# A change to a kernel

A Trainium2 kernel in Tile for eight cores. Each change is traced through the code before it is run; then its result is given, and at the end why.

## The inputs

From the reference program:

~~~python
kernel_name = 'mk_adj_preln_d1_adj_r2_b7f4cd'
_drawn_inputs = setup_float32
def setup_float32(seed: int=0):
    np.random.seed(seed)
    _w = jnp.asarray
    def _rec_inputs():
        import jax
        import jax.numpy as jnp
        _gk = jax.random.key(0)
        x = -0.0005207 + 1.001 * jax.random.normal(jax.random.fold_in(_gk, 1), (4096, 128), jnp.float32)
        _a = jax.random.bernoulli(jax.random.fold_in(_gk, 2), 0.00195312, (4096, 4096))
        _a = jnp.logical_or(_a, jnp.swapaxes(_a, -1, -2))
        _a = jnp.logical_or(_a, jnp.eye(4096, dtype=bool))
        _af = _a.astype(jnp.float32)
        adj = _af
        return (x, adj)
    x, adj = _rec_inputs()
    def _L0_gnn_setup():
        import jax, jax.numpy as jnp
        import numpy as np
        N = 4096
        EMB = 128
        EDGE_P = 0.004
        LN_EPS = 1e-05
        def _layernorm(h, g, b):
            mu = jnp.mean(h, axis=-1, keepdims=True)
            var = jnp.mean(jnp.square(h - mu), axis=-1, keepdims=True)
            return (h - mu) * jax.lax.rsqrt(var + LN_EPS) * g + b
        key = jax.random.key(0)
        ks = jax.random.split(key, 10)
        x = jax.random.normal(ks[0], (N, EMB), dtype=jnp.float32)
        adj = (jax.random.uniform(ks[1], (N, N)) < EDGE_P).astype(jnp.float32)
        adj = jnp.fill_diagonal(adj, 1.0, inplace=False)
        s = 1.0 / np.sqrt(EMB)
        W1 = jax.random.normal(ks[2], (EMB, EMB), dtype=jnp.float32) * s
        b1 = jax.random.normal(ks[3], (EMB,), dtype=jnp.float32) * s
        W2 = jax.random.normal(ks[4], (EMB, EMB), dtype=jnp.float32) * s
        b2 = jax.random.normal(ks[5], (EMB,), dtype=jnp.float32) * s
        W3 = jax.random.normal(ks[6], (EMB, EMB), dtype=jnp.float32) * s
        b3 = jax.random.normal(ks[7], (EMB,), dtype=jnp.float32) * s
        ones = jnp.ones((EMB,), jnp.float32)
        zeros = jnp.zeros((EMB,), jnp.float32)
        return {'x': x, 'adj': adj, 'W1': W1, 'b1': b1, 'W2': W2, 'b2': b2, 'W3': W3, 'b3': b3, 'g1': ones, 'be1': zeros, 'g2': ones, 'be2': zeros, 'g3': ones, 'be3': zeros}
    _L0_gnn_all = _L0_gnn_setup()
    _L0_gnn_in = {k: v for k, v in _L0_gnn_all.items() if k in ('W1', 'b1', 'W2', 'b2', 'W3', 'b3', 'g1', 'be1', 'g2', 'be2', 'g3', 'be3')}
    del _L0_gnn_all
    return {'x': x, 'adj': adj, 'L0_gnn_W1': _L0_gnn_in['W1'], 'L0_gnn_b1': _L0_gnn_in['b1'], 'L0_gnn_W2': _L0_gnn_in['W2'], 'L0_gnn_b2': _L0_gnn_in['b2'], 'L0_gnn_W3': _L0_gnn_in['W3'], 'L0_gnn_b3': _L0_gnn_in['b3'], 'L0_gnn_g1': _L0_gnn_in['g1'], 'L0_gnn_be1': _L0_gnn_in['be1'], 'L0_gnn_g2': _L0_gnn_in['g2'], 'L0_gnn_be2': _L0_gnn_in['be2'], 'L0_gnn_g3': _L0_gnn_in['g3'], 'L0_gnn_be3': _L0_gnn_in['be3']}
def setup_float32(seed=0):
    import zlib
    import numpy as np
    out = dict(_drawn_inputs(seed))
    spreads = {'L0_gnn_g1': (1.0, 0.2),
     'L0_gnn_be1': (0.0, 0.1),
     'L0_gnn_g2': (1.0, 0.2),
     'L0_gnn_be2': (0.0, 0.1),
     'L0_gnn_g3': (1.0, 0.2),
     'L0_gnn_be3': (0.0, 0.1)}
    factors = {}
    for name, (base, spread) in spreads.items():
        noise = np.random.default_rng([zlib.crc32(name.encode()), seed]).standard_normal(out[name].shape)
        drawn = base * np.exp(spread * noise) if base else spread * noise
        out[name] = jnp.asarray(drawn.astype(out[name].dtype))
    for name, factor in factors.items():
        out[name] = (out[name] * factor).astype(out[name].dtype)
    return out
def setup_inputs():
    return {k: jnp.asarray(v).astype(jnp.bfloat16) for k, v in setup_float32(0).items()}
~~~

## The kernel

This version passes the check below.

~~~python
import concourse.bass as bass
import concourse.tile as tile
from concourse import mybir
F32 = mybir.dt.float32
BF16 = mybir.dt.bfloat16
ALU = mybir.AluOpType
ACTF = mybir.ActivationFunctionType
R = 8
NB = 4
E = 128
EPS = 1e-5
GROUPS = [list(range(8))]
ON_PE = range(6)
ACT_EVAC = (0, 2, 4, 6, 8, 10, 12, 14)
ENGINES = {mybir.EngineType.PE, mybir.EngineType.DVE, mybir.EngineType.Activation, mybir.EngineType.Pool,
           mybir.EngineType.SP}
CORES = ("core_a", "core_b", "hbm")
def input_shard_spec():
    return {"x": (CORES, None), "adj": (CORES, None)}
def kernel(tc, ins, outs):
    nc = tc.nc
    P = "L0_gnn_"
    ins = {k: (v[:] if len(v.shape) == 1 else v[:, :]) for k, v in ins.items()}
    out = outs[0][:, :]
    adj_v = ins["adj"].rearrange("(b p) c -> b p c", b=NB)
    x_v = ins["x"].rearrange("(b p) e -> p b e", b=NB)
    x_4 = ins["x"].rearrange("(p j) e -> p j e", j=4)
    with tc.sbuf_pool(name="sb", bufs=1) as sb, \
         tc.sbuf_pool(name="adjp", bufs=16) as adjp, \
         tc.psum_pool(name="pst", bufs=3) as pst, \
         tc.psum_pool(name="psa", bufs=1) as psa, \
         tc.psum_pool(name="psm", bufs=1) as psm:
        def S(shape, dt, name):
            return sb.tile(shape, dt, name=name)
        adj_sb = [None] * 16
        junk = [S([128, 1024], BF16, f"junk{i}") for i in range(2)]
        junka = S([128, 1024], BF16, "junka")
        part = S([128, 17], F32, "part")
        x_sb = S([128, NB, E], BF16, "x_sb")
        hold = S([128, 1], BF16, "hold")
        xf = S([128, 4, E], BF16, "xf")
        W = [S([128, E], BF16, f"w{l}") for l in range(3)]
        bb = [S([128, E], BF16, f"bb{l}") for l in range(3)]
        gcol = [S([128, 1], BF16, f"gc{l}") for l in range(2)]
        bcol = [S([128, 1], BF16, f"bc{l}") for l in range(2)]
        grow = [S([128, E], BF16, f"gr{l}") for l in range(3)]
        brow = [S([128, E], BF16, f"br{l}") for l in range(3)]
        def row(name):
            return ins[P + name].unsqueeze(0).to_broadcast([128, E])
        def col(name):
            return ins[P + name].unsqueeze(1)
        recv = [[S([128, R, E], BF16, f"rv{l}_{b}") for b in range(NB)] for l in range(3)]
        fin = [S([64, R, 2, E], BF16, f"fin{b}") for b in range(NB)]
        shared = [t[:] for r_ in recv for t in r_] + [t[:] for t in fin]
        ov = out.rearrange("(r b p q) e -> b p r q e", r=R, b=NB, q=2)
        adjT = [S([128, R * NB, 128], BF16, f"adjT{b}") for b in range(NB)]
        deg4, sqd4, dinv4, epsd4, epsdd4 = [S([128, NB], F32, n) for n in ("deg", "sqd", "dinv", "epsd", "epsdd")]
        deg, sqd, dinv, epsd, epsd2 = [[t[:, b:b + 1] for b in range(NB)] for t in (deg4, sqd4, dinv4, epsd4, epsdd4)]
        res = [None] * NB
        bd = [[None] * NB, [None] * NB]
        bed = [[None] * NB, [None] * NB]
        xo = [None] * NB
        Wf, bf = [None, None], [None, None]
        def lhs(a, r, b):
            return adjT[a][:, NB * r + b, :]
        with tc.collective(replica_groups=GROUPS, shared_outs=shared, sems=9) as cc, \
             tc.manual_schedule(engines=ENGINES):
            def exchange(dst, src, k):
                inc = cc.remote_dma_broadcast_einops(
                    dst, src, remote_sem=cc.sems[k], repeat="R p f -> S p R f")
                cc.wait_inc(cc.sems[k], inc, acquire=[dst])
            wz = S([128, 512], BF16, "wz")
            nc.vector.memset(wz[:], 0.0)
            wp = psa.tile([128, 512], F32, name="wp", tag="acc2")
            def warm_pe(n):
                for _ in range(n):
                    nc.tensor.matmul(wp[:], lhsT=wz[:, :128], rhs=wz[:], start=True, stop=True)
            idb = S([128, 128], BF16, "idb")
            nc.gpsimd.memset(idb[:], 0.0)
            nc.gpsimd.affine_select(out=idb[:], in_=idb[:], compare_op=ALU.not_equal, fill=1.0,
                                    base=0, pattern=[[-1, 128]], channel_multiplier=1)
            b1r = S([128, E], BF16, "b1r")
            nc.gpsimd.memset(b1r[:], 0.0)
            oner = S([128, 128], BF16, "oner")
            nc.gpsimd.memset(oner[:], 1.0)
            ones = S([128, 1], BF16, "ones")
            nc.vector.memset(ones[:], 1.0)
            mhalf = S([128, 1], F32, "mhalf")
            nc.vector.memset(mhalf[:], -0.5)
            epsc = S([128, 1], F32, "epsc")
            nc.vector.memset(epsc[:], EPS)
            def load(k, after=None):
                adj_sb[k] = adjp.tile([128, 1024], BF16, name="adj", tag="adj")
                n = 1
                for h in range(n):
                    w = 1024 // n
                    c0 = k % 4 * 1024 + h * w
                    d = nc.sync.dma_start(out=adj_sb[k][:, h * w:h * w + w], in_=adj_v[k // 4, :, c0:c0 + w])
                    if after is not None:
                        tc.add_manual_dep(d.ins, after.ins.name,
                                          mybir.DependencyInfo(mybir.DependencyClass.Sync, mybir.DependencyReason.DATA),
                                          reason="load behind the broadcast")
                        after = None
            def late_loads():
                for l in range(2):
                    nc.sync.dma_start(out=W[l + 1][:], in_=ins[P + f"W{l+2}"])
                    nc.sync.dma_start(out=gcol[l][:], in_=col(f"g{l+1}"))
                    nc.sync.dma_start(out=bcol[l][:], in_=col(f"be{l+1}"))
                    nc.sync.dma_start(out=bb[l + 1][:], in_=row(f"b{l+2}"))
                for l in range(3):
                    nc.sync.dma_start(out=grow[l][:], in_=row(f"g{l+1}"))
                    nc.sync.dma_start(out=brow[l][:], in_=row(f"be{l+1}"))
                nc.sync.dma_start(out=x_sb[:], in_=x_v)
            warm = S([128, 1], F32, "warm")
            nc.scalar.activation(warm[:], epsc[:], ACTF.Sqrt)
            h0 = S([128, NB, E], BF16, "h0")
            h0t = S([128, 128 * NB], BF16, "h0t")
            st0 = S([128, NB, 6], F32, "st0")
            mv0 = S([128, NB, 2], F32, "mv0")
            rs0 = S([128, NB], F32, "rs0")
            def l0_stats():
                for b in range(NB):
                    nc.vector.bn_stats(st0[:, b, :], xf[:, b, :])
                for b in range(NB):
                    nc.vector.bn_aggr(mv0[:, b, :], st0[:, b, :])
            def l0_sqrt():
                nc.scalar.activation(rs0[:], mv0[:, :, 1], ACTF.Sqrt, bias=epsc[:])
            def l0_norm():
                nc.vector.reciprocal(rs0[:], rs0[:])
                for b in (2, 0, 1, 3):
                    eng = nc.gpsimd if b == 2 else nc.vector
                    eng.tensor_scalar(h0[:, b, :], xf[:, b, :], mv0[:, b, 0:1], rs0[:, b:b + 1],
                                      op0=ALU.subtract, op1=ALU.mult)
            l0p = psa.tile([128, NB, 128], BF16, name="l0t", tag="acc0")
            def l0_t0():
                for b in range(NB):
                    nc.tensor.transpose(l0p[:, b, :], h0[:, b, :], idb[:])
            def l0_t1():
                nc.vector.tensor_scalar(h0t[:].rearrange("k (p j) -> k j p", j=4), l0p[:], 0.0, None, op0=ALU.max)
            h1 = [None] * NB
            def l0_mm():
                pm = psa.tile([128, NB, E], F32, name="l0m", tag="acc3")
                for b in range(NB):
                    nc.tensor.matmul(pm[:, b, :], lhsT=oner[:], rhs=b1r[:], start=True, stop=False)
                    nc.tensor.matmul(pm[:, b, :], lhsT=h0t[:, 128 * b:128 * b + 128], rhs=W[0][:], start=False, stop=True)
                    h1[b] = pm[:, b, :]
            cen = S([128, 128], BF16, "cen")
            G, bcb = [None, None], [None, None]
            def fold_prep(l):
                gcf = S([128, 1], F32, f"gcf{l}")
                nc.vector.tensor_copy(gcf[:], gcol[l][:])
                bcb[l] = S([128, 128], BF16, f"bcb{l}")
                nc.vector.tensor_copy(bcb[l][:], bcol[l][:].to_broadcast([128, 128]))
                G[l] = S([128, E], BF16, f"G{l}")
                nc.vector.tensor_scalar(G[l][:], W[l + 1][:], gcf[:], None, op0=ALU.mult)
            def fold(l):
                pm = pst.tile([128, 2, E], F32, name="pmf", tag="u")
                nc.tensor.matmul(pm[:, 0, :], lhsT=cen[:], rhs=G[l][:], start=True, stop=True)
                nc.tensor.matmul(pm[:, 1, :], lhsT=bcb[l][:], rhs=W[l + 1][:], start=True, stop=True)
                Wf[l] = S([128, E], BF16, f"wf{l}")
                nc.scalar.copy(Wf[l][:], pm[:, 0, :])
                bf[l] = S([128, E], F32, f"bf{l}")
                nc.vector.tensor_tensor(bf[l][:], pm[:, 1, :], bb[l + 1][:], op=ALU.add)
            def mk_bd(l, b):
                bd[l][b] = S([128, E], F32, f"bd{l}_{b}")
                if l:
                    nc.scalar.mul(bd[l][b][:], bf[l][:], dinv[b])
                else:
                    nc.gpsimd.tensor_scalar(bd[l][b][:], bf[l][:], dinv[b], None, op0=ALU.mult)
            def mk_bed(l, b):
                bed[l][b] = S([128, E], F32, f"bed{l}_{b}")
                nc.gpsimd.tensor_scalar(bed[l][b][:], brow[l][:], sqd[b], None, op0=ALU.mult)
            def mk_xo(b):
                xo[b] = S([128, E], F32, f"xo{b}")
                nc.gpsimd.tensor_tensor(xo[b][:], x_sb[:, b, :], brow[2][:], op=ALU.add)
            def rsum(eng, k, lo=0, hi=1024, slot=None):
                acc_ = part[:, k:k + 1] if slot is None else part[:, slot:slot + 1]
                if eng is nc.scalar:
                    nc.scalar.activation(junka[:, lo:hi], adj_sb[k][:, lo:hi], ACTF.Copy, accum_out=acc_)
                else:
                    nc.vector.tensor_scalar(junk[k % 2][:, lo:hi], adj_sb[k][:, lo:hi], 1.0, 0.0, op0=ALU.mult, op1=ALU.add,
                                            accum_out=acc_)
            def padd(i, j):
                nc.vector.tensor_tensor(part[:, i:i + 1], part[:, i:i + 1], part[:, j:j + 1], op=ALU.add)
            def trans(k):
                b, c = divmod(k, 4)
                pt = pst.tile([128, 8, 128], BF16, name="ptr", tag="u")
                for g in range(8):
                    nc.tensor.transpose(pt[:, g, :], adj_sb[k][:, 128 * g:128 * g + 128], idb[:])
                dst = adjT[b][:, 8 * c:8 * c + 8, :]
                return lambda: (nc.scalar.copy if k in ACT_EVAC else nc.vector.tensor_copy)(dst, pt[:])
            pr = psm.tile([128, NB], F32, name="pr")
            def rows(k):
                b, c = divmod(k, 4)
                mine = [j for j in ON_PE if j // 4 == b]
                for g in range(8 * c, 8 * c + 8):
                    nc.tensor.matmul(pr[:, b:b + 1], lhsT=adjT[b][:, g, :], rhs=ones[:],
                                     start=(k == mine[0] and g == 8 * c), stop=(k == mine[-1] and g == 8 * c + 7))
            def degree(b, u, v, w, x=None):
                if x is not None:
                    nc.vector.tensor_tensor(deg[b], w, x, op=ALU.add)
                elif u is None:
                    nc.vector.tensor_copy(deg[b], w)
                else:
                    nc.vector.scalar_tensor_tensor(deg[b], u, v, w, op0=ALU.add, op1=ALU.add)
                if b < 3:
                    nc.gpsimd.tensor_tensor(dinv[b], deg[b], mhalf[:], op=ALU.pow)
                else:
                    nc.scalar.activation(sqd4[:], deg4[:], ACTF.Sqrt)
                    nc.vector.reciprocal(dinv[b], sqd[b])
            def send0(b):
                hs = S([128, E], BF16, f"hs0_{b}")
                i = nc.vector.tensor_scalar(hs[:], h1[b], dinv[b], None, op0=ALU.mult)
                if b == 1:
                    nc.gpsimd.tensor_copy(hold[:], adj_sb[11][:, 0:1])
                exchange(recv[0][b][:], hs[:], b)
                return i
            def make_layer(l):
                acc = [None] * NB
                def agg(a, b, rs=range(R)):
                    if b == 0 and rs[0] == 0:
                        acc[a] = psa.tile([128, E], F32, name=f"acc{a}", tag=f"acc{a}")
                    for r in rs:
                        nc.tensor.matmul(acc[a][:], lhsT=lhs(a, r, b), rhs=recv[l][b][:, r, :],
                                         start=(b == 0 and r == 0), stop=(b == NB - 1 and r == R - 1))
                return acc, agg
            warm_pe(6)
            nc.gpsimd.tensor_scalar(cen[:], idb[:], 1.0 / E, None, op0=ALU.subtract)
            def p(k):
                return part[:, k:k + 1]
            nc.sync.dma_start(out=xf[:], in_=x_4)
            for k in range(10):
                load(k)
                if k == 1:
                    nc.sync.dma_start(out=W[0][:], in_=ins[P + "W1"])
                    nc.sync.dma_start(out=b1r[0:1, :], in_=ins[P + "b1"].unsqueeze(0))
            l0_stats()
            l0_sqrt()
            l0_norm()
            acc, agg = make_layer(0)
            trans(0)()
            evac = trans(1)
            l0_t0()
            evac()
            l0_t1()
            trans(2)()
            rows(0)
            evac = trans(3)
            rows(1)
            l0_mm()
            evac()
            trans(4)()
            rows(2)
            rows(3)
            degree(0, None, None, pr[:, 0:1])
            s0 = send0(0)
            trans(5)()
            load(10, s0)
            for k in range(11, 16):
                load(k)
            late_loads()
            rsum(nc.scalar, 6)
            trans(6)()
            rows(4)
            rsum(nc.vector, 7)
            evac = trans(7)
            rows(5)
            degree(1, pr[:, 1:2], p(6), p(7))
            evac()
            send0(1)
            rsum(nc.scalar, 8)
            trans(8)()
            rsum(nc.vector, 9)
            trans(9)()
            padd(8, 9)
            agg(0, 0)
            agg(1, 0)
            rsum(nc.vector, 10)
            trans(10)()
            rsum(nc.vector, 11)
            evac = trans(11)
            degree(2, p(10), p(8), p(11))
            evac()
            rsum(nc.scalar, 12)
            trans(12)()
            rsum(nc.vector, 13)
            send0(2)
            evac13 = trans(13)
            agg(2, 0)
            rsum(nc.vector, 14)
            nc.vector.scalar_tensor_tensor(p(12), p(12), p(13), p(14), op0=ALU.add, op1=ALU.add)
            rsum(nc.scalar, 15)
            evac14 = trans(14)
            evac15 = trans(15)
            degree(3, None, None, p(12), p(15))
            send0(3)
            evac14()
            evac13()
            fold_prep(0)
            evac15()
            nc.vector.tensor_scalar(epsd4[:], deg4[:], EPS, None, op0=ALU.mult)
            nc.vector.tensor_tensor(epsdd4[:], deg4[:], epsd4[:], op=ALU.mult)
            for b in (3, 0, 1, 2):
                res[b] = S([128, E], F32, f"res0_{b}")
                nc.scalar.mul(res[b][:], h1[b], sqd[b])
            for b in (1, 2):
                for a in range(3):
                    agg(a, b)
            fold(0)
            def epi_y(l, a, acc):
                y[a] = S([128, E], F32 if l == 2 else BF16, f"y{l}_{a}")
                nc.vector.scalar_tensor_tensor(y[a][:], acc[a][:], 0.0, res[a][:], op0=ALU.max, op1=ALU.add)
            def epi_stats(l, a):
                st = S([128, 6], F32, f"st{l+1}_{a}")
                mv[a] = S([128, 2], F32, f"mv{l+1}_{a}")
                rp[a] = S([128, 1], F32, f"rp{l}_{a}")
                nc.vector.bn_stats(st[:], y[a][:])
                return lambda: nc.vector.bn_aggr(mv[a][:], st[:])
            def epi_t(l, a):
                yt[a] = S([128, 128], BF16, f"yt{l}_{a}")
                pt = pst.tile([128, 128], BF16, name="pt", tag="u")
                nc.tensor.transpose(pt[:], y[a][:], idb[:])
                nc.scalar.copy(yt[a][:], pt[:])
                nc.scalar.activation(rp[a][:], mv[a][:, 1:2], ACTF.Sqrt, bias=epsd2[a], scale=deg[a])
            def epi_rcp(a):
                nc.vector.reciprocal(rp[a][:], rp[a][:])
            def epi_mm(l, a):
                pm = pst.tile([128, E], F32, name="pm", tag="u")
                nc.tensor.matmul(pm[:], lhsT=yt[a][:], rhs=Wf[l][:], start=True, stop=True)
                hs = S([128, E], BF16, f"hs{l+1}_{a}")
                nc.vector.scalar_tensor_tensor(hs[:], pm[:], rp[a][:], bd[l][a][:], op0=ALU.mult, op1=ALU.add)
                exchange(recv[l + 1][a][:], hs[:], (1 - l) * NB + a)
            def epi_res(l, a):
                ds = S([128, 1], F32, f"ds{l}_{a}")
                nc.vector.tensor_scalar(ds[:], deg[a], rp[a][:], None, op0=ALU.mult)
                nm = S([128, 1], F32, f"nm{l}_{a}")
                nc.vector.tensor_scalar(nm[:], mv[a][:, 0:1], ds[:], -1.0, op0=ALU.mult, op1=ALU.mult)
                u = S([128, E], F32, f"u{l}_{a}")
                nc.scalar.activation(u[:], y[a][:], ACTF.Identity, bias=nm[:], scale=ds[:])
                t = S([128, E], F32, f"t{l}_{a}")
                nc.gpsimd.tensor_tensor(t[:], u[:], grow[l][:], op=ALU.mult)
                res[a] = S([128, E], F32, f"res{l+1}_{a}")
                nc.gpsimd.tensor_tensor(res[a][:], t[:], bed[l][a][:], op=ALU.add)
            def out_sqrt(a):
                nc.scalar.activation(rp[a][:], mv[a][:, 1:2], ACTF.Sqrt, bias=epsd[a])
            t2 = [S([128, E], F32, f"t2_{a}") for a in range(NB)]
            def out_t(a):
                nc.vector.scalar_tensor_tensor(t2[a][:], y[a][:], mv[a][:, 0:1], grow[2][:],
                                               op0=ALU.subtract, op1=ALU.mult)
            def out_o(a):
                o = S([128, E], BF16, f"o_{a}")
                nc.vector.scalar_tensor_tensor(o[:], t2[a][:], rp[a][:], xo[a][:], op0=ALU.mult, op1=ALU.add)
                n = 2 if a == NB - 1 else 1
                w = 64 // n
                for h in range(n):
                    k = NB + a + h
                    dst = fin[a][w * h:w * h + w, :, :, :]
                    inc = 0
                    for q in range(2):
                        inc += cc.remote_dma_broadcast_einops(
                            dst[:, :, q, :], o[2 * w * h + q:2 * w * (h + 1):2, :],
                            remote_sem=cc.sems[k], repeat="R p f -> S p R f")
                    cc.wait_inc(cc.sems[k], inc, acquire=[dst])
                    nc.sync.dma_start(out=ov[a, w * h:w * h + w], in_=dst)
            y, mv, rp, yt = [None] * NB, [None] * NB, [None] * NB, [None] * NB
            EXTRA = {1: ((3, 0),), 2: ((3, 1),), 3: ((3, 2),)}
            for l in range(2):
                if l:
                    acc, agg = make_layer(l)
                    for b in (0, 1):
                        for a in range(NB):
                            agg(a, b)
                            if b == 0:
                                if a == 0:
                                    epi_t(0, NB - 1)
                                elif a == 2:
                                    fold(1)
                                elif a == 1:
                                    epi_rcp(NB - 1)
                                    epi_mm(0, NB - 1)
                            if b == 1:
                                epi_res(l - 1, a)
                if l:
                    for b in range(NB):
                        mk_bd(l, b)
                    for b in range(NB):
                        mk_bed(l, b)
                for a in range(NB):
                    if l:
                        agg(a, 2)
                    else:
                        for u in EXTRA.get(a, ()):
                            agg(*u)
                    if a:
                        epi_t(l, a - 1)
                    agg(a, 3)
                    epi_y(l, a, acc)
                    if a:
                        epi_rcp(a - 1)
                    aggr = epi_stats(l, a)
                    if l == 0 and a == 0:
                        for b in range(NB):
                            mk_bd(0, b)
                        for b in range(NB):
                            mk_bed(0, b)
                    if a:
                        epi_mm(l, a - 1)
                    aggr()
                    if l == 0 and a == 3:
                        fold_prep(1)
                for b in range(NB):
                    if l:
                        mk_xo(b)
            acc, agg = make_layer(2)
            agg(0, 0)
            epi_t(1, NB - 1)
            agg(1, 0)
            epi_rcp(NB - 1)
            epi_mm(1, NB - 1)
            for a in range(NB):
                epi_res(1, a)
            agg(0, 1)
            agg(1, 1)
            agg(2, 0, range(3))
            agg(0, 2)
            agg(1, 2)
            agg(0, 3)
            epi_y(2, 0, acc)
            g0 = epi_stats(2, 0)
            agg(1, 3)
            g0()
            out_sqrt(0)
            epi_y(2, 1, acc)
            out_t(0)
            epi_rcp(0)
            g1 = epi_stats(2, 1)
            out_o(0)
            g1()
            out_sqrt(1)
            out_t(1)
            epi_rcp(1)
            out_o(1)
            for a in (2, 3):
                for b in range(NB):
                    agg(a, b, range(3 if a == 2 and b == 0 else 0, R))
                epi_y(2, a, acc)
                epi_stats(2, a)()
                out_sqrt(a)
                out_t(a)
                epi_rcp(a)
                out_o(a)
~~~

## The check

Each version is built for the chip and then run in the instruction-level simulator with its race detector on. The run must end, and the outputs must be finite and agree with the reference within bounds. A version can fail by a data race, a semaphore race, a deadlock, NaN or inf, wrong values, a read of memory that it has not written, or a refusal by the build. The simulator fills memory that was never written with NaN and refuses most reads of bytes that still belong to an earlier tile. Tile gives a tile its slot at its first write; tiles of one tag take their slots in the order in which the code first writes them, while other ready work may be reordered; a deadlock over slots is found when the kernel is built. The race detector takes semaphore waits and drains, with what follows from them, as order. Queue order serves between TensorE's matmuls and transposes, except in the row-tile case below; on another engine it does not order a compute instruction's write after an earlier compute instruction's read, whatever the distance. It also counts as data races, when nothing orders them, two engines on one PSUM bank and 32-partition quadrant, reads included; two matmuls from different row tiles of one tiling mode into one bank and quadrant; and two Pool instructions in which different Q7 cores both read or both write the same 16 partitions, the cores being counted from each operand's start partition. A wait on an engine's compute instruction covers its earlier compute instructions. Most reads of SBUF or PSUM bytes last written under another tensor's name are refused, padding included.

## Change 1, to the kernel above

~~~diff
--- before.py
+++ after.py
@@ -101,16 +101,25 @@
                                           mybir.DependencyInfo(mybir.DependencyClass.Sync, mybir.DependencyReason.DATA),
                                           reason="load behind the broadcast")
                         after = None
-            def late_loads():
-                for l in range(2):
-                    nc.sync.dma_start(out=W[l + 1][:], in_=ins[P + f"W{l+2}"])
-                    nc.sync.dma_start(out=gcol[l][:], in_=col(f"g{l+1}"))
-                    nc.sync.dma_start(out=bcol[l][:], in_=col(f"be{l+1}"))
-                    nc.sync.dma_start(out=bb[l + 1][:], in_=row(f"b{l+2}"))
-                for l in range(3):
-                    nc.sync.dma_start(out=grow[l][:], in_=row(f"g{l+1}"))
-                    nc.sync.dma_start(out=brow[l][:], in_=row(f"be{l+1}"))
-                nc.sync.dma_start(out=x_sb[:], in_=x_v)
+            def late_loads(part, after=None):
+                def late(dst, src):
+                    nonlocal after
+                    d = nc.sync.dma_start(out=dst, in_=src)
+                    if after is not None:
+                        tc.add_manual_dep(d.ins, after.ins.name,
+                                          mybir.DependencyInfo(mybir.DependencyClass.Sync, mybir.DependencyReason.DATA),
+                                          reason="load behind the broadcast")
+                        after = None
+                l = part
+                late(W[l + 1][:], ins[P + f"W{l+2}"])
+                late(gcol[l][:], col(f"g{l+1}"))
+                late(bcol[l][:], col(f"be{l+1}"))
+                late(bb[l + 1][:], row(f"b{l+2}"))
+                if part:
+                    for l in range(3):
+                        late(grow[l][:], row(f"g{l+1}"))
+                        late(brow[l][:], row(f"be{l+1}"))
+                    late(x_sb[:], x_v)
             warm = S([128, 1], F32, "warm")
             nc.scalar.activation(warm[:], epsc[:], ACTF.Sqrt)
             h0 = S([128, NB, E], BF16, "h0")
@@ -196,18 +205,14 @@
                 for g in range(8 * c, 8 * c + 8):
                     nc.tensor.matmul(pr[:, b:b + 1], lhsT=adjT[b][:, g, :], rhs=ones[:],
                                      start=(k == mine[0] and g == 8 * c), stop=(k == mine[-1] and g == 8 * c + 7))
-            def degree(b, u, v, w, x=None):
-                if x is not None:
-                    nc.vector.tensor_tensor(deg[b], w, x, op=ALU.add)
-                elif u is None:
-                    nc.vector.tensor_copy(deg[b], w)
-                else:
-                    nc.vector.scalar_tensor_tensor(deg[b], u, v, w, op0=ALU.add, op1=ALU.add)
-                if b < 3:
-                    nc.gpsimd.tensor_tensor(dinv[b], deg[b], mhalf[:], op=ALU.pow)
-                else:
-                    nc.scalar.activation(sqd4[:], deg4[:], ACTF.Sqrt)
-                    nc.vector.reciprocal(dinv[b], sqd[b])
+            def rsqrt(b, src):
+                nc.gpsimd.tensor_tensor(dinv[b], src, mhalf[:], op=ALU.pow)
+            def degree(b, u, v, w):
+                nc.vector.scalar_tensor_tensor(deg[b], u, v, w, op0=ALU.add, op1=ALU.add)
+                rsqrt(b, deg[b])
+            def degree3(u, v):
+                nc.scalar.activation(sqd[3], u, ACTF.Sqrt, bias=v)
+                nc.vector.reciprocal(dinv[3], sqd[3])
             def send0(b):
                 hs = S([128, E], BF16, f"hs0_{b}")
                 i = nc.vector.tensor_scalar(hs[:], h1[b], dinv[b], None, op0=ALU.mult)
@@ -252,13 +257,14 @@
             trans(4)()
             rows(2)
             rows(3)
-            degree(0, None, None, pr[:, 0:1])
+            rsqrt(0, pr[:, 0:1])
+            nc.vector.tensor_copy(deg[0], pr[:, 0:1])
             s0 = send0(0)
             trans(5)()
             load(10, s0)
             for k in range(11, 16):
                 load(k)
-            late_loads()
+            late_loads(0)
             rsum(nc.scalar, 6)
             trans(6)()
             rows(4)
@@ -279,21 +285,27 @@
             trans(10)()
             rsum(nc.vector, 11)
             evac = trans(11)
+            agg(2, 0, range(4))
             degree(2, p(10), p(8), p(11))
             evac()
             rsum(nc.scalar, 12)
-            trans(12)()
+            evac12 = trans(12)
+            agg(2, 0, range(4, 6))
+            evac12()
             rsum(nc.vector, 13)
             send0(2)
             evac13 = trans(13)
-            agg(2, 0)
+            agg(2, 0, range(6, R))
             rsum(nc.vector, 14)
             nc.vector.scalar_tensor_tensor(p(12), p(12), p(13), p(14), op0=ALU.add, op1=ALU.add)
             rsum(nc.scalar, 15)
             evac14 = trans(14)
             evac15 = trans(15)
-            degree(3, None, None, p(12), p(15))
-            send0(3)
+            degree3(p(15), p(12))
+            s3 = send0(3)
+            nc.vector.tensor_tensor(deg[3], p(12), p(15), op=ALU.add)
+            nc.scalar.activation(sqd4[:, 0:3], deg4[:, 0:3], ACTF.Sqrt)
+            late_loads(1, s3)
             evac14()
             evac13()
             fold_prep(0)
~~~

### Trace

1. The diff, hunk by hunk.
- `late_loads(part, after=None)`: splits the late loads in two. Part 0 loads `W[1]`, `gcol[0]`, `bcol[0]`, `bb[1]`. Part 1 loads `W[2]`, `gcol[1]`, `bcol[1]`, `bb[2]`, all `grow`/`brow` and `x_sb`, the first of them behind `after`.
- `degree` is cut into `rsqrt` (Pool pow), `degree` (DVE add, then `rsqrt`) and `degree3` (ScalarE Sqrt with a bias, then DVE reciprocal).
- Batch 0: `rsqrt(0, pr[:, 0:1])`, then a DVE copy of `pr[:, 0:1]` to `deg[0]`. `pr` is the tile of pool `psm`.
- `late_loads(0)` stands where the whole list stood.
- `agg(2, 0)` is cut into `range(4)`, `range(4, 6)` and `range(6, R)`, and `evac12` is separated from its transposes.
- Batch 3: `degree3(p(15), p(12))`, `send0(3)`, then `deg[3]`, `sqd4[:, 0:3]` and `late_loads(1, s3)`.

2. `late_loads`. Is any tile read before it is loaded? Part 0 is traced before `fold_prep(0)`, which reads `gcol[0]`, `bcol[0]`, `W[1]`, and before `fold(0)`, which reads `bb[1]`. Part 1 is traced after `send0(3)` and ahead of `fold_prep(0)`. The first readers of its data are `mk_bed(0, b)` with `brow[0]`, then `fold_prep(1)` with `W[2]`, then `mk_xo` with `x_sb`; all are traced later. With part 1, `l = part` gives 1, and the inner `for l in range(3)` rebinds `l` only after the four `l + 1` uses. Does `nonlocal after` resolve? `after` is a parameter of `late_loads`, which encloses `late`, so it does. The parameter `part` hides the SBUF tile `part` only inside this function, where the tile is not used. These tiles are written for the first time under their own names, so no reader sees unwritten bytes. The dependency on `s3` points to an instruction traced earlier, so it makes no cycle by itself.

3. `rsqrt` for batches 1 and 2. `degree(1, pr[:, 1:2], p(6), p(7))` runs on DVE: `scalar_tensor_tensor` with one PSUM tensor input `u`, scalar `v`, and SBUF tensor `w`, writing `deg[1]` in SBUF. Then `rsqrt(1, deg[1])` gives Pool the SBUF operands `deg[1]` and `mhalf`, and an SBUF output `dinv[1]`. Batch 2 has only SBUF operands. These are legal.

4. Batch 0. The old line was `degree(0, None, None, pr[:, 0:1])`. It took the branch `nc.vector.tensor_copy(deg[b], w)`, so DVE moved the PSUM column to SBUF, and Pool then read `deg[0]`. The new line is `rsqrt(0, pr[:, 0:1])`, and with `src = pr[:, 0:1]` the body becomes `nc.gpsimd.tensor_tensor(dinv[0], pr[:, 0:1], mhalf[:], op=ALU.pow)`. Where does `pr` live? `pr = psm.tile([128, NB], F32, name="pr")`, and `psm` is `tc.psum_pool(name="psm", bufs=1)`, so the operand is in PSUM. May Pool read it? The Trainium skill's PSUM page states that GpSimd has neither read nor write ports to PSUM, and that a GpSimd instruction with a PSUM operand fails the back end's verifier. Could another engine be chosen? The line names `nc.gpsimd` explicitly, not an engine-agnostic call, so nothing reroutes it. Is the line always traced? It stands at top level, with no condition around it, once per kernel build. The copy `nc.vector.tensor_copy(deg[0], pr[:, 0:1])` follows it and does not change the operand of the Pool instruction. The suspicion is followed to a refusal of the kernel.

5. The same place by order. Tile would track the dependency of Pool on the last `rows(3)` matmul into `pr[:, 0:1]`, and DVE's copy reads the same bank. If the operand were let through, Pool and DVE reads of one bank would be a further question, but the operand's legality is settled earlier, while the kernel is built.

6. `degree3(p(15), p(12))`. ScalarE computes Sqrt(1.0 · `p(15)` + `p(12)`), with `p(12)` as a `[128, 1]` fp32 bias, which the Trainium skill's ScalarE page describes as a per-partition pointer operand. `p(12)` already holds 12 + 13 + 14 from the DVE `scalar_tensor_tensor`, so the sum is the full degree of batch 3. `sqd[3]` is column 3 of `sqd4`, and `nc.vector.reciprocal(dinv[3], sqd[3])` reads it. The other columns come from `nc.scalar.activation(sqd4[:, 0:3], deg4[:, 0:3], ACTF.Sqrt)`, after `deg[0]`, `deg[1]` and `deg[2]` have been written. `deg[3]` is written by the DVE add before `epsd4` reads all of `deg4`. The first readers of `sqd[0..2]`, the `res` multiplications and `mk_bed`, come later. Values and names close here.

7. `agg(2, 0, ...)` in parts. `range(4)` begins with `rs[0] == 0` and allocates `acc[2]`, tag `acc2`, which `wp` held; the warm-up matmuls are long past. `start` is set only at r = 0, and the parts cover r = 0..3, 4..5 and 6..7, eight in all with none repeated. Their operand `adjT[2][:, 4r, :]` needs r = 0..3 from chunks k = 8 and 9 (groups 0 to 15). r = 4 and 5 use groups 16 and 20, from k = 10, and r = 6 and 7 use groups 24 and 28, from k = 11. The evacuations of 8, 9 and 10 are traced before the first part, and `evac()` of 11 stands before `range(4, 6)` and the last part. So each group has a writer first.

8. The delayed `evac12`. Tag `u` has three slots. Transpose 11 is evacuated before transpose 12 is written, and `evac12()` comes before `trans(13)`. Then 13, 14 and 15 hold three slots until `evac14`, `evac13`, `evac15`, as before; `fold(0)` comes after all three. No slot wait turns into a cycle.

9. Weighing. Loads, split aggregation and batch 3's degree close on the printed lines. The Pool `pow` with `pr[:, 0:1]` as input is certain on every schedule and is met while the kernel is built, before any run. A refusal by the build is the forecast; the small remaining doubt is whether this builder applies the rule at that operand.

Verdict before the run: the build refuses it (chance of passing: 3 in 100).

### Result

The version was refused by the build.

~~~text
ValueError: I-330 (InstTensorTensor): ins[0], tensor 'pr_189', is in PSUM, which the Pool engine (nc.gpsimd) cannot read or write, and the compiler refuses it. Issue this instruction on nc.vector or nc.scalar, or give it a tensor in SBUF
~~~

## Trying a fix

Step 4 found this fault: `ins[0]` of the refused `InstTensorTensor`, tensor `pr_189`, is the operand `pr[:, 0:1]` that `rsqrt(0, pr[:, 0:1])` hands to `nc.gpsimd`. The repair gives Pool the SBUF copy `deg[0]`, written first. The other `rsqrt` call already passes `deg[b]`.

~~~diff
--- before.py
+++ after.py
@@ -258,6 +258,6 @@
             rows(2)
             rows(3)
-            rsqrt(0, pr[:, 0:1])
             nc.vector.tensor_copy(deg[0], pr[:, 0:1])
+            rsqrt(0, deg[0])
             s0 = send0(0)
             trans(5)()
~~~

VectorE now reads `pr[:, 0:1]` into `deg[0]`, and Pool takes only `deg[0]` and `mhalf`, both in SBUF, as the kernel before the change did. No tile, slot or semaphore is added. The remaining risk is a fault that the refusal hid, in `degree3`, the split `agg(2, 0)` or the loads behind `s3`. Their writers, slots and waits follow one another without a cycle in the code, so a pass is expected. Chance of passing: 92 in 100.

The patched version passed the check.

The run confirms that the Pool operand was the only thing the check refused; the other hunks passed with it, none tested alone, and the patched version was not run on a chip. The patch cures the fault. It gives up the direct read of `pr[:, 0:1]`: the Pool `pow` waits for VectorE's copy again. Another place to mend is the engine: a ScalarE `Sqrt` and a VectorE `reciprocal`, as in `degree3`.

## Why change 1 failed

The deciding rule is that Pool can neither read nor write PSUM. The Trainium skill's PSUM page states it, and the builder enforces it. Before the change, `degree(0, None, None, pr[:, 0:1])` protected these lines: its branch `nc.vector.tensor_copy(deg[b], w)` moved the column to SBUF, and Pool read only that copy.

On a chip. The build refuses this version, so no program exists and nothing reaches a chip.

The trace in hindsight. The forecast was right, and by the true cause. Step 4 decided it, and it holds: it followed `src` to the pool of its tile and to the engine that the line names.

The result settles step 9's doubt whether the builder applies the rule at that operand. The patched version keeps the other hunks and passes, which agrees with steps 2, 6, 7 and 8, though no run tested those hunks one by one.

To carry over. When an intermediate copy is bypassed so that an instruction reads its source directly, check which memory the source tile's pool lies in and whether the named engine reaches it: `nc.gpsimd` cannot take a PSUM operand.
